# A change to a kernel

A Trainium2 kernel in raw Bass for eight cores. Each change is traced through the code before it is run; then its result is given, and at the end why.

## The inputs

From the reference program:

~~~python
kernel_name = 'mk_conv_attn_hybrid_d2_conv_nchw256_r2_8dfcd2'
~~~

The reference program's inputs, by name, type and shape, before any split over the cores:

~~~text
x: float32 [16, 128, 32, 32]
L0_conv_key_v_input_reduction: float32 [16, 128, 32, 32]
L0_conv_Wq: float32 [256, 128]
L0_conv_gq: float32 [256]
L0_conv_bq: float32 [256]
L0_conv_mq: float32 [256]
L0_conv_vq: float32 [256]
L0_conv_Wkv: float32 [32, 128]
L0_conv_gkv: float32 [32]
L0_conv_bkv: float32 [32]
L0_conv_mkv: float32 [32]
L0_conv_vkv: float32 [32]
L0_conv_Wp: float32 [128, 256]
L0_conv_gp: float32 [128]
L0_conv_bp: float32 [128]
L0_conv_mp: float32 [128]
L0_conv_vp: float32 [128]
L1_attn_ln_a_g: float32 [4, 128]
L1_attn_ln_a_b: float32 [4, 128]
L1_attn_Wq: float32 [4, 128, 256]
L1_attn_Wk: float32 [4, 128, 256]
L1_attn_Wv: float32 [4, 128, 256]
L1_attn_Wg: float32 [4, 128, 24]
L1_attn_Wo: float32 [4, 256, 128]
L1_attn_ln_f_g: float32 [2, 128]
L1_attn_ln_f_b: float32 [2, 128]
L1_attn_W1: float32 [2, 128, 256]
L1_attn_b1: float32 [2, 256]
L1_attn_W2: float32 [2, 256, 128]
L1_attn_b2: float32 [2, 128]
L1_ffn_router_w: float32 [8, 128]
L1_ffn_w1: float32 [8, 128, 128]
L1_ffn_b1: float32 [8, 128]
L1_ffn_w2: float32 [8, 128, 128]
L1_ffn_b2: float32 [8, 128]
~~~

## The kernel

This version passes the check below. Parts that the changes do not touch are left out, as marked.

~~~python
from contextlib import ExitStack
import concourse.bass as bass
import concourse.mybir as mybir
import numpy as np
F32 = mybir.dt.float32
BF16 = mybir.dt.bfloat16
F32R = mybir.dt.float32r
U32 = mybir.dt.uint32
ALU = mybir.AluOpType
ACT = mybir.ActivationFunctionType
AX = mybir.AxisListType
P = 128
CORES = 8
BATCH, C, TOK = 16, 128, 1024
IMAGES = BATCH // CORES
H, DH = 8, 32
# ... lines 17 to 21 left out
HC = P // DH
CH = H // HC
LAYERS, FFNS = 4, 2
FF = 2 * C
EXPERTS = 8
# ... lines 27 to 32 left out
LNG = WO + CH * C
LNB = LNG + 1
# ... lines 35 to 37 left out
FLNG = FB1 + CH
FLNB = FLNG + 1
# ... lines 40 to 52 left out
def build(nc, x, constants, tri, iota8, nsa_w, ffn_w, conv_wq, conv_wp, conv_wkv, conv_bn,
          moe_w1, moe_w2, moe_rw, moe_b1, moe_b2, x1_store, out):
    ctx = ExitStack()
    with ctx:
# ... lines 57 to 67 left out
        identb = sb("identb", [P, P], BF16)
        maskb = sb("maskb", [P, HC * P], BF16)
# ... lines 70 to 132 left out
        def moments(dve, src, tiles, slots, before, measured=stats_ready, ready=moments_ready):
# ... lines 134 to 210 left out
        mw1 = own_flat[:, 0:EXPERTS * C].rearrange("p (e c) -> p e c", e=EXPERTS)
        mw2 = own_flat[:, EXPERTS * C:2 * EXPERTS * C].rearrange("p (e c) -> p e c", e=EXPERTS)
# ... lines 213 to 247 left out
        def loads_and_spills(sp):
            for dst, src in ((bn[:], conv_bn), (const[:], constants[:, 0:2 * P]), (cwq_in, conv_wq.rearrange("(a p) c -> p a c", p=P)),
                             (cwp_in, conv_wp), (cwkv_in, conv_wkv)):
                sp.dma_start(dst, src).then_inc(weights_in, 16)
            sp.dma_start(xins[0], x[0]).then_inc(x_in[0], 16)
            for dst, src in ((mask_in, constants[:, C_MASK:C_MASK + HC * P]), (tri_in, tri), (iota[:], iota8)):
                sp.dma_start(dst, src).then_inc(masks_in, 16)
            sp.dma_start(xins[1], x[1]).then_inc(x_in[1], 16)
            for dst, src in ((w[:], nsa_w[:, 0:2, :]), (f_all[:], ffn_w), (mrw[:], moe_rw), (mb1[:], moe_b1), (mb2[:], moe_b2)):
                sp.dma_start(dst, src).then_inc(layer_weights_in, 16)
            for b in range(IMAGES):
                sp.wait_ge(x1_ready, G * (b + 1))
                sp.dma_start(x1_store[b], x1s[b]).then_inc(x1_spilled, 16)
        def fold_act(act):
            act.wait_ge(weights_in, 16 * FOLD_LOADS)
            nc.scalar.activation(identb[:], ident, ACT.Copy).then_inc(const_ready, 1)
# ... lines 264 to 270 left out
            nc.scalar.activation(maskb[:], mask_in, ACT.Copy)
            nc.scalar.activation(e_top[:], ident[:, 0:1], ACT.Exp, scale=0.0)
            nc.scalar.activation(trib[:], tri_in, ACT.Copy)
            nc.scalar.activation(not_first[:], ident[:, 0:1], ACT.Copy, scale=-1.0, bias=1.0)
# ... lines 275 to 289 left out
        def fold_pe(pe):
# ... lines 291 to 298 left out
            for a in range(CH):
                nc.tensor.matmul(ps[0:BIAS_PARTS, 3, a * P:(a + 1) * P], off_parts[:, :, a], identb[:], start=True, stop=True)
            nc.tensor.matmul(ps[0:BIAS_PARTS, 4, 0:C], off_parts[:, :, 2], identb[:], start=True, stop=True).then_inc(folded_t, 1)
        def fold_variance(dve):
            dve.wait_ge(weights_in, 16 * FOLD_LOADS)
            for lo, n, v in ((0, 2, VQ), (2, 1, VP), (3, 1, VKV)):
                ins = nc.vector.tensor_scalar(bn_var[:, lo:lo + n], bn[:, v:v + n], BN_EPS, None, ALU.add)
# ... lines 306 to 334 left out
        def group_statistics(dve, b):
# ... lines 336 to 342 left out
            nc.vector.scalar_tensor_tensor(gsum[:, 1:2], gmv[:, 0:1], gmv[:, 0:1], gmv[:, 1:2],
                                           ALU.mult, ALU.add).then_inc(gsum_ready, 1)
        def group_variance(dve, b):
# ... lines 346 to 350 left out
            nc.vector.scalar_tensor_tensor(gvar[:], gmom[:, 1:2], LN_EPS, gvar[:], ALU.add,
# ... lines 352 to 359 left out
        def conv_softmax(dve, b):
# ... lines 361 to 376 left out
            for a in range(pairs):
# ... lines 378 to 381 left out
                nc.vector.tensor_reduce(totals, rows, AX.X, ALU.add).then_inc(q_total, 1)
# ... lines 383 to 424 left out
        def convolutions_pool(pool):
# ... lines 426 to 431 left out
            for b in range(IMAGES):
# ... lines 433 to 438 left out
                for g in range(G):
                    some = slice(R * g, R * (g + 1))
                    pool.wait_ge(conv_moments, R * (G * b + g + 1))
                    nc.gpsimd.tensor_scalar(var_both[:, 0, some], mv[:, some, 1], LN_EPS, None, ALU.add)
                    nc.gpsimd.tensor_scalar(var_both[:, 1, some], mv[:, some, 1], 1 + LN_EPS, LN_EPS ** 2, ALU.mult,
                                            ALU.add).then_inc(conv_veps, 1)
# ... lines 445 to 512 left out
        def convolutions_act(act):
            fold_act(act)
            for b in range(IMAGES):
                for a in range(2):
                    act.wait_ge(kv_ps, 2 * b + a + 1)
                    nc.scalar.activation(kv_c[:, a * BANK:(a + 1) * BANK], ps[0:2 * DH, a, :], ACT.Identity,
                                         bias=bn_off[0:2 * DH, 3:4], scale=bn_inv[0:2 * DH, 3:4]).then_inc(kv_ready, 1)
                act.wait_ge(kmax_ready, b + 1)
                nc.scalar.activation(kv_c[0:DH, :], kv_c[0:DH, :], ACT.Exp, bias=kmax[:, 0:1]).then_inc(kexp_ready, 1)
# ... lines 522 to 555 left out
        own_ready = sem("own_ready")
# ... lines 557 to 595 left out
        experts_loaded = sem("experts_loaded")
# ... lines 597 to 623 left out
        up = big_a
# ... lines 625 to 636 left out
        SEGS = LAYERS * IMAGES * G
        PER = R * CH
        UNITS = SEGS * PER
        TILES = SEGS * R
# ... lines 641 to 657 left out
        def fht_side(seg):
            return (seg + 1) % G if seg + 1 < SEGS else seg % G
# ... lines 660 to 670 left out
        for k in range(SEGS):
            nxt = PER * (k + 1)
            last = k == SEGS - 1
            places = [(UNITS, LAST_TAIL + n) for n in range(len(TAIL))] if last else [(nxt + n, place) for n, place in TAIL]
# ... lines 675 to 685 left out
        for k in range(1, SEGS):
# ... lines 687 to 690 left out
        for s in range(UNITS + 1):
            now, parts = s < UNITS, range(unit(s)[1] + 1)
# ... lines 693 to 696 left out
        for n in range(len(TAIL)):
            X_ORDER = X_ORDER + jobs_at(UNITS, LAST_TAIL + n)
        X_USE = {key: n for n, key in enumerate(X_ORDER)}
        X_BANK = [XBANK + n % XBANKS if n < STEADY else XBANK + 2 + n % 2 for n in range(len(X_ORDER))]
        def used_before(n, bank):
            return max([m for m in range(n) if X_BANK[m] == bank], default=None)
        X_AFTER = [used_before(n, bank) for n, bank in enumerate(X_BANK)]
        LAST_KV = [max([(name, k, r) for name in ("qk", "vg") for r in range(R)], key=X_USE.get) for k in range(SEGS)]
# ... lines 705 to 727 left out
        CHUNKS_BEFORE = [sum(unit(v)[1] + 1 for v in range(u)) for u in range(UNITS + 1)]
# ... lines 729 to 734 left out
        WEIGHTED = [sum(weight_steps(m) for m in range(n)) for n in range(TILES + 1)]
        def terms_count(tile):
            return R + tile % R + 2 + (tile % R == 0)
        TERMED = [sum(2 + (m % R == 0) for m in range(n)) for n in range(TILES + 1)]
# ... lines 739 to 741 left out
        for k in range(SEGS):
            g = k % G
            slot = 0
            for r in OWN_ORDER:
                t, n = R * g + max(r, 0), max(r, 0) + 1
                q = q_tok[:, t, :].rearrange("p (h d) -> p h d", h=H).unsqueeze(1).broadcast_to([P, n, H, DH])
                if r == BEFORE:
                    keys, dst = kv_prev[:, g, 0, :].rearrange("p (h d) -> p h d", h=H).unsqueeze(1), lw[:, t, :, 0].unsqueeze(1)
                else:
                    keys, dst = kv[:, g, 0:n, 0, :].rearrange("p j (h d) -> p j h d", h=H), lg[:, t, :, 0:n].rearrange("p h j -> p j h")
                OWN_JOBS.append((r, n, slot, q, keys, dst))
                slot += n
        OWN_STEPS = R + 1
        def previous_loads(segs):
            return segs + segs // G
        NORMS = [("head", k) for k in range(G, GROUPS)]
        for k in range(SEGS):
            if has_ffn(k):
                NORMS.append(("ffn", k))
            if k + GROUPS < SEGS:
                NORMS.append(("head", k + GROUPS))
        FFN_NORMS = [k for what, k in NORMS if what == "ffn"]
        HEAD_NORMS = list(range(G, SEGS))
        UPDATES = [key for key in X_ORDER if key[0] in ("wo", "ff2")]
        UPDATES_PER_TAIL = 2
        def slots_of(seg):
            first = R * (seg % GROUPS)
# ... lines 769 to 776 stand in the diff
                  ("up", 1, 1), ("add", 0, 6), ("add", 0, 7), ("share", 1), ("gelu", 1, 1)]
        for m in range(1, GROUPS):
            more = m + 1 < GROUPS
            meanwhile = {0: [("bias", m)], 1: [("out", m - 1)]}
            if more:
                meanwhile[0] = meanwhile[0] + [("rows", m + 1)]
                meanwhile.update({2: [("norm", m + 1)], 3: [("channels", m + 1)], 4: [("logits", m + 1)], 5: [("route", m + 1)],
                                6: [("share", m + 1)]})
            for e in range(EXPERTS):
                FINISH += [("down", m, e)] + meanwhile.get(e, []) + [("add", m, e)]
                coming = (m, e + 2) if e + 2 < EXPERTS else (m + 1, e + 2 - EXPERTS)
                if coming[0] < GROUPS:
                    FINISH += [("up", *coming), ("gelu", *coming)]
        FINISH.append(("out", GROUPS - 1))
        ROWS_BANK, LOGITS_BANK, DOWN_BANK = KBANK, KBANK + 1, XBANK
        def group(g):
            return slice(R * g, R * (g + 1))
        CHANNEL_BANKS = (1,) + (ROWS_BANK,) * (GROUPS - 1)
        OUT_BANK = XBANK + 2
        def last_tail(n):
            return jobs_at(UNITS, LAST_TAIL + n)
        def hidden(seg):
            first = R * (seg % GROUPS)
            return xa[:, first:first + R, :].rearrange("p t c -> p (t c)")
        def by_gpsimd(u):
            return u // CH < TILES - 1
        def values_times_weights(engine, u):
            seg, g, r, a, t = unit(u)
            return engine.tensor_tensor(
                terms[:, u // CH % 2, a * P:(a + 1) * P, 0:R].rearrange("p (h d) j -> p h j d", h=HC),
                v_sel[:, u % VSLOTS, :].rearrange("p (h j d) -> p h j d", h=HC, j=R),
                pt[:, t, a * HC:(a + 1) * HC, R:2 * R].unsqueeze(3).broadcast_to([P, HC, R, DH]), ALU.mult)
# ... lines 809 to 815 stand in the diff
        def kv_whole(seg, a):
            return kv[:, seg % G, :, :, a * P:(a + 1) * P].rearrange("p j k (h d) -> p h (j k) d", h=HC)
        def kv_half(seg, part, a):
            return kv_part[:, seg % G, part, a * HC:(a + 1) * HC, :].rearrange("p h (x d) -> p h x d", d=DH)
        def low_part(eng, engine, seg, a, ready):
            eng.wait_ge(high_ready, CH * seg + a + 1)
            engine.tensor_tensor(kv_half(seg, 1, a), kv_whole(seg, a), kv_half(seg, 0, a).bitcast(F32),
                                 ALU.subtract).then_inc(ready, 1)
        def layers():
            with nc.Block() as block:
                @block.sync
                def _(sp):
                    loads_and_spills(sp)
                    def next_weights(i):
                        filled(sp, ("wo", GROUPS * i + GROUPS - 1, 0))
                        sp.dma_start(w[:, i % 2], nsa_w[:, (i + 2) % LAYERS, :]).then_inc(w_loaded, 16)
                        sp.wait_ge(w_loaded, 16 * (i + 1))
                    for k in range(SEGS):
                        g = k % G
                        evacuated(sp, max([("qk", k, R - 1), ("vg", k, R - 1)], key=X_USE.get))
                        sp.dma_start(kv_prev[1:P, g], kv[0:P - 1, g, R - 1]).then_inc(prev_in, 16)
                        if g:
                            sp.dma_start(kv_prev[0:1, g], kv[P - 1:P, g - 1, R - 1]).then_inc(prev_in, 16)
# ... lines 839 to 853 stand in the diff
                        b, g = divmod(m, G)
                        sp.wait_ge(outt_ready, m + 1)
                        sp.dma_start(out[b, :, g * BANK:(g + 1) * BANK], out_c[:, m * BANK:(m + 1) * BANK]).then_inc(out_stored, 16)
                @block.scalar
                def _(act):
                    def out(key, dst, src, func, last=True, **kw):
                        ins = nc.scalar.activation(dst, src, func, **kw)
                        if last:
                            ins.then_inc(act_out, 1)
                    def evacuate(key):
                        name, seg, n = key
                        g, cur = seg % G, weights_of(seg)
                        if name in DVE_KEYS:
                            return
                        bank = x_bank(key)
                        filled(act, key)
                        if name == "ht":
                            if seg % GROUPS == 0 and layer_of(seg) >= 2:
                                act.wait_ge(w_loaded, 16 * (layer_of(seg) - 1))
                            out(key, columns(g), bank.rearrange("c (r n) -> c r n", r=R), ACT.Identity,
                                bias=cur[:, LNB:LNB + 1], scale=cur[:, LNG:LNG + 1])
                        elif name == "fht":
                            f = f_all[:, ffn_of(seg)]
                            out(key, columns(fht_side(seg)), bank.rearrange("c (r n) -> c r n", r=R), ACT.Identity,
                                bias=f[:, FLNB:FLNB + 1], scale=f[:, FLNG:FLNG + 1])
                        elif name == "qt":
                            out(key, qT[:, n, g * BANK:(g + 1) * BANK], bank, ACT.Copy, scale=SCALE)
                        elif name == "kc":
                            if seg >= 2 * G:
                                act.wait_ge(s_ready, PER * (seg - g - G))
                            out(key, k_mean[:, seg // G % 2, :, g * P:(g + 1) * P], bank[:, 0:CH * P].rearrange("p (a n) -> p a n", a=CH),
                                ACT.Copy, scale=1.0 / R)
                        elif name == "vc":
                            out(key, vc[:, g * HD:(g + 1) * HD], bank[:, 0:HD], ACT.Copy, scale=1.0 / R)
                        elif name == "qk":
                            if seg >= G:
                                act.wait_ge(o_ready, R * (seg - 1))
                            out(key, q_tok[:, R * g + n, :], bank[:, 0:HD], ACT.Copy, last=False)
                            out(key, kv[:, g, n, 0, :], bank[:, HD:2 * HD], ACT.Copy)
                        elif name == "vg":
                            out(key, kv[:, g, n, 1, :], bank[:, 0:HD], ACT.Copy, last=False)
                            out(key, gates[:, R * g + n].rearrange("p a h -> p (a h)"), bank[:, HD:HD + 3 * H], ACT.Exp, scale=-1.0)
                        elif name == "ot":
                            out(key, oT[:, n, :], bank, ACT.Copy)
                        elif name == "ff1":
                            out(key, z_buf[:, n, :], bank, ACT.Identity, bias=f_all[:, ffn_of(seg), FB1 + n:FB1 + n + 1])
# ... lines 900 to 908 left out
                    def exponentials(s):
# ... lines 910 to 912 left out
                        for h in range(HC):
                            nc.scalar.activation(e_tok[:, s % 2, h, 0:n], score(s, h), ACT.Exp,
                                                 bias=max_of(s)[:, h:h + 1],
# ... lines 916 to 924 left out
                    for s in range(UNITS + 2):
                        seg, g, r, a, t = unit(s)
                        now = s < UNITS
                        q = s % PER
                        evacuate_all(s, 0)
                        if s % CH == 0 and 0 < s <= UNITS:
# ... lines 931 to 945 left out
                        if s + 1 < UNITS:
# ... lines 947 to 965 left out
                        if 1 <= s <= UNITS:
# ... lines 967 to 977 left out
                    for step, *of in FINISH:
# ... lines 979 to 981 left out
                        if step == "tail":
                            evacuate_all(UNITS, LAST_TAIL + of[0])
# ... lines 984 to 990 left out
                        elif step == "gelu":
# ... lines 992 to 996 left out
                            nc.scalar.activation(up[:, e % 2, columns_g], ps[:, k % 2, :], ACT.Gelu,
                                                 bias=mb1[:, e:e + 1]).then_inc(up_ready, 1)
# ... lines 999 to 1003 left out
                def _(pe):
# ... lines 1005 to 1009 left out
                    def project(key):
                        name, seg, n = key
                        g, cur = seg % G, weights_of(seg)
                        bank = free(key)
                        if name in ("ht", "fht"):
                            if name == "fht":
                                pe.wait_ge(normed, R * (FFN_NORMS.index(seg) + 1))
                            elif seg >= G:
                                pe.wait_ge(head_normed, R * (HEAD_NORMS.index(seg) + 1))
                            rows = hn[:, R * g:R * (g + 1)] if name == "fht" or seg < G else hn_head
                            for r in range(R):
                                last = nc.tensor.transpose(bank[:, r * P:(r + 1) * P], rows[:, r, :], ident)
                        elif name == "qt":
                            evacuated(pe, ("ht", seg, 0))
                            if seg % GROUPS == 0 and layer_of(seg) >= 2:
                                pe.wait_ge(w_loaded, 16 * (layer_of(seg) - 1))
                            last = nc.tensor.matmul(bank, cur[:, WQ + n * P:WQ + (n + 1) * P], columns(g), start=True, stop=True)
                        elif name == "kc":
                            pe.wait_ge(hm_ready, seg + 1)
                            for a in range(CH):
                                last = nc.tensor.matmul(bank[:, a * P:(a + 1) * P], cur[:, WK + a * P:WK + (a + 1) * P],
                                                        h_mean[:, g * P:(g + 1) * P], start=True, stop=True)
                        elif name == "vc":
                            last = nc.tensor.matmul(bank[:, 0:HD], h_mean[:, g * P:(g + 1) * P], cur[:, WV:WV + HD],
                                                    start=True, stop=True)
                        elif name == "qk":
                            t = R * g + n
                            evacuated(pe, ("qt", seg, 1))
                            for a in range(CH):
                                nc.tensor.transpose(bank[:, a * P:(a + 1) * P], qT[:, a, t * P:(t + 1) * P], ident)
                            last = nc.tensor.matmul(bank[:, HD:2 * HD], hT[:, tile_columns(t)], cur[:, WK:WK + HD], start=True, stop=True)
                        elif name == "vg":
# ... lines 1042 to 1049 stand in the diff
                        elif name == "wo":
                            evacuated(pe, ("ot", seg, CH - 1))
                            for r in range(R):
                                for a in range(CH):
                                    last = nc.tensor.matmul(bank[:, r * C:(r + 1) * C], oT[:, a, r * P:(r + 1) * P],
                                                            cur[:, WO + a * C:WO + (a + 1) * C], start=(a == 0), stop=(a == CH - 1))
                        elif name == "ff1":
                            evacuated(pe, ("fht", seg, 0))
                            last = nc.tensor.matmul(bank, f_all[:, ffn_of(seg), F1 + n * P:F1 + (n + 1) * P], columns(fht_side(seg)),
                                                    start=True, stop=True)
                        elif name == "ff2":
                            pe.wait_ge(leaky_ready, CH * (FFN_SEGS.index(seg) + 1))
                            for r in range(R):
                                for a in range(CH):
                                    last = nc.tensor.matmul(bank[:, r * C:(r + 1) * C], z_buf[:, a, r * P:(r + 1) * P],
                                                            f_all[:, ffn_of(seg), F2 + a * C:F2 + (a + 1) * C],
                                                            start=(a == 0), stop=(a == CH - 1))
                        last.then_inc(x_full, 1)
# ... lines 1068 to 1076 stand in the diff
                            if r == 0:
                                evacuated(pe, ("qt", seg, a))
                                evacuated(pe, ("kc", seg, 0))
                            if u:
                                pe.wait_ge(exp_ready, HC * u)
                        else:
                            pe.wait_ge(first_pair, u + 1)
                        n = (g + 1) * P
                        for h in range(2 * pair, 2 * pair + 2):
                            rows = slice(h * DH, (h + 1) * DH)
                            last = nc.tensor.matmul(score(u, h), qT[rows, a, t * P:(t + 1) * P], k_mean[rows, seg // G % 2, a, 0:n],
                                                    start=pair == 0, stop=False)
                        if pair == 0:
                            last.then_inc(first_pair, 1)
                        else:
                            for b in range(2):
                                masked = ps[:, b, :].rearrange("p (k x) -> p k x", k=PAIRS)[:, :, g * P:n]
                                last = nc.tensor.matmul(masked, identb[:], maskb[:, 0:PAIRS * P].rearrange("p (k x) -> p k x", k=PAIRS),
                                                        start=False, stop=True)
                            last.then_inc(s_ready, 1)
                    def score_pairs(u):
                        for pair in range(PAIRS):
                            score_pair(u, pair)
                    def gather(u):
                        seg, g, r, a, t = unit(u)
                        evacuated(pe, ("hot", u, g))
# ... lines 1103 to 1133 left out
                    for s in range(UNITS + 1):
                        seg, g, r, a, t = unit(s)
                        now = s < UNITS
                        ahead = s + 1 < UNITS
# ... lines 1138 to 1179 left out
                    for step, *of in FINISH:
                        m = of[0] if of else 0
                        g = m % G
                        if step == "tail":
                            project_all(UNITS, LAST_TAIL + of[0])
                        elif step == "channels":
                            pe.wait_ge(row_normed, R * (m + 1))
                            if m == 0:
                                pe.wait_ge(exp_ready, HC * UNITS)
# ... lines 1189 to 1193 left out
                        elif step == "logits":
# ... lines 1195 to 1197 left out
                            else:
                                pe.wait_ge(kdot_ready, UNITS)
                                pe.wait_ge(v_out, UNITS)
# ... lines 1201 to 1209 left out
                        elif step == "bias":
# ... lines 1211 to 1217 left out
                        elif step == "up":
                            e = of[1]
                            k = EXPERTS * m + e
                            if k == 0:
                                pe.wait_ge(experts_loaded, 32)
# ... lines 1223 to 1226 left out
                            nc.tensor.matmul(ps[:, k % 2, :], mw1[:, e, :], columns(g), start=True, stop=True).then_inc(up_ps, 1)
                        elif step == "down":
# ... lines 1229 to 1231 left out
                            if k == 0:
                                for bank in (DOWN_BANK, DOWN_BANK + 1):
                                    read_out(pe, X_ORDER[used_before(len(X_ORDER), bank)])
                            if k >= 2:
                                pe.wait_ge(down_used, R * (k - 1))
                            for r in range(R):
                                lo = g * BANK + r * P
                                last = nc.tensor.matmul(ps[:, DOWN_BANK + k % 2, r * C:(r + 1) * C], up[:, e % 2, lo:lo + P], mw2[:, e, :],
# ... lines 1240 to 1251 left out
                def _(pool):
                    def own_products(seg, jobs):
                        for k in [OWN_STEPS * seg + job for job in jobs]:
                            r, n, slot, q, keys, dst = OWN_JOBS[k]
                            if seg:
                                pool.wait_ge(own_ready, k - OWN_STEPS + 1)
# ... lines 1258 to 1265 left out
                    def norm(what, seg):
# ... lines 1267 to 1270 left out
                        nc.gpsimd.tensor_scalar(veps[:, some], mv[:, some, 1], LN_EPS, None, ALU.add).then_inc(veps_ready, 1)
# ... lines 1272 to 1283 left out
                    def ffn_offset(seg):
                        rows = xa[:, slots_of(seg)[0]:slots_of(seg)[-1] + 1, :]
                        pool.wait_ge(normed, R * (FFN_NORMS.index(seg) + 1))
                        nc.gpsimd.tensor_tensor(rows, rows, f_all[:, ffn_of(seg), FB2:FB2 + C].unsqueeze(1).broadcast_to([P, R, C]),
                                                ALU.add).then_inc(offset_ready, 1)
# ... lines 1289 to 1302 left out
                    def chained(sem, count, ins):
                        ins.then_inc(sem, 1)
                        pool.wait_ge(sem, count)
                    def open_gates(seg):
# ... lines 1307 to 1309 left out
                        nc.gpsimd.tensor_scalar(some, some, 1.0, None, ALU.add).then_inc(gates_ready, 1)
# ... lines 1311 to 1334 left out
                    def own_block_total(seg):
# ... lines 1336 to 1340 left out
                        chained(total_step, 2 * seg + 2, nc.gpsimd.tensor_tensor(total, total, own_exp[:, g, 0], ALU.add))
# ... lines 1342 to 1354 left out
                    def weights(tile):
# ... lines 1356 to 1365 left out
                        if r == R - 1:
# ... lines 1367 to 1371 left out
                            chained(weight_step, step + 2, nc.gpsimd.tensor_tensor(
                                pt[:, t, :, 0:R], pt[:, t, :, 0:R], own_w[:].unsqueeze(2).broadcast_to([P, H, R]), ALU.add))
# ... lines 1374 to 1379 left out
                        if r:
                            last = nc.gpsimd.tensor_tensor(pt[:, t, :, r - 1:r + 1], pt[:, t, :, r - 1:r + 1], pw[:, t], ALU.add)
                        else:
                            last = nc.gpsimd.tensor_tensor(pt[:, t, :, 0], pt[:, t, :, 0], pw[:, t, :, 1], ALU.add)
# ... lines 1384 to 1399 left out
                            nc.gpsimd.tensor_tensor(
                                buf[:, :, n].rearrange("p (h d) -> p h d", h=H),
                                kv_prev[:, g, 1, :].rearrange("p (h d) -> p h d", h=H),
                                pw[:, t, :, 0].unsqueeze(2).broadcast_to([P, H, DH]), ALU.mult).then_inc(term_ready, 1)
                            n += 1
                        blocks_term(tile, n)
                    def row_norm(m):
                        pool.wait_ge(row_moments, R * (m + 1))
                        nc.gpsimd.tensor_scalar(veps[:, group(m)], mv[:, group(m), 1], LN_EPS, None, ALU.add).then_inc(row_veps, 1)
                        pool.wait_ge(row_veps, m + 1)
                        nc.gpsimd.tensor_tensor(rstd[:, group(m)], veps[:, group(m)], minus_half[:, group(m)], ALU.pow).then_inc(row_rstd, 1)
                    convolutions_pool(pool)
                    pool.wait_ge(layer_weights_in, 16 * LATE_LOADS)
                    pool.wait_ge(const_ready, CONST_READY)
                    own_products(0, range(3))
                    open_gates(0)
                    window_less(0, 0)
                    selection_less(0)
                    for tile in range(TILES):
                        seg, r = divmod(tile, R)
                        ahead = seg + 1 < SEGS
                        if r < 2:
                            own_products(seg, [3 + r])
                        if r == R - 1:
                            if ahead:
                                own_products(seg + 1, range(3))
# ... lines 1426 to 1432 stand in the diff
                            window_less(seg, 1)
                            own_arguments(seg)
                        if r == R - 1 and ahead:
                            open_gates(seg + 1)
                            window_less(seg + 1, 0)
                        if tile + 1 < TILES:
                            selection_less(tile + 1)
                        if tile == 0:
                            for k in range(G, GROUPS):
                                norm("head", k)
                        if r == 0 and seg:
                            if has_ffn(seg - 1):
                                norm("ffn", seg - 1)
                                ffn_norm(seg - 1)
                                ffn_offset(seg - 1)
                            elif seg - 1 + GROUPS < SEGS:
                                norm("head", seg - 1 + GROUPS)
                        if r == R - 1:
                            if seg and has_ffn(seg - 1) and seg - 1 + GROUPS < SEGS:
                                norm("head", seg - 1 + GROUPS)
                            if seg + G < SEGS:
                                head_norm(seg + G)
                    def gap_exponential(m):
                        some = group(m % G)
                        pool.wait_ge(gap_ready, m + 1)
                        nc.gpsimd.tensor_tensor(gap[:, some], euler[:, some], gap[:, some], ALU.pow).then_inc(gap_exp, 1)
                    for step, *of in FINISH:
                        if step == "route":
                            gap_exponential(of[0])
                        elif step == "norm_ffn":
                            norm("ffn", SEGS - 1)
                            ffn_norm(SEGS - 1)
                            ffn_offset(SEGS - 1)
# ... lines 1466 to 1468 left out
                def _(dve):
# ... lines 1470 to 1475 left out
                    def block_mean(seg):
                        evacuated(dve, ("ht", seg, 0))
                        g = seg % G
                        nc.vector.tensor_reduce(h_mean[:, g * P:(g + 1) * P],
                                                hT[:].rearrange("c (r n) -> c n r", r=R)[:, g * P:(g + 1) * P, :],
                                                AX.X, ALU.add).then_inc(hm_ready, 1)
                    def largest(u):
                        if u < UNITS:
                            dve.wait_ge(s_ready, u + 1)
                            nc.vector.tensor_reduce(max_of(u).rearrange("p (k b) -> p k b", k=PAIRS), scores(u), AX.X, ALU.max, negate=True).then_inc(negmax_ready, 1)
# ... lines 1486 to 1499 left out
                    def selected_scores(u):
                        seg, g, r, a, t = unit(u)
                        dve.wait_ge(kdot_ready, u + 1)
                        nc.vector.tensor_reduce(lg[:, t, a * HC:(a + 1) * HC, R:2 * R], prod[:, u % 2], AX.X, ALU.add).then_inc(sel_ready, 1)
# ... lines 1504 to 1506 left out
                    def hide_first(tile):
                        seg, g, r, t = local(tile)
                        dve.wait_ge(sel_ready, CH * (tile + 1))
                        if g == 0:
                            nc.vector.tensor_scalar(lg[:, t, :, R:2 * R], lg[:, t, :, R:2 * R], first_mask[:, 0:1], None,
                                                    ALU.add).then_inc(masked_ready, 1)
                    def selection_max(tile):
# ... lines 1514 to 1516 left out
                        dve.wait_ge(own_ready, OWN_STEPS * seg + OWN_ORDER.index(r) + 1)
# ... lines 1518 to 1520 left out
                    def selection_sum(tile):
                        dve.wait_ge(sel_exp, tile + 1)
                        nc.vector.tensor_reduce(sums[:, local(tile)[3], 1, :], ex[:, tile % 2], AX.X, ALU.add).then_inc(sel_sum, 1)
                    def selected_values(u):
                        dve.wait_ge(weight_step, WEIGHTED[TILES])
# ... lines 1526 to 1531 left out
                    def add_terms(tile):
# ... lines 1533 to 1540 left out
                        nc.vector.tensor_reduce(o_tok[:, r, :], terms[:, tile % 2, :, 0:terms_count(tile)],
                                                AX.X, ALU.add).then_inc(o_ready, 1)
                    def own_scores(seg, jobs):
                        for k in [OWN_STEPS * seg + job for job in jobs]:
                            _, n, slot, _, _, dst = OWN_JOBS[k]
                            dve.wait_ge(own_mul, k + 1)
                            nc.vector.tensor_reduce(dst, own_prod[:, slot:slot + n].rearrange("p j (h d) -> p j h d", h=H),
                                                    AX.X, ALU.add).then_inc(own_ready, 1)
                    def own_block_score(seg):
                        g = seg % G
                        dve.wait_ge(own_ready, OWN_STEPS * (seg + 1))
                        nc.vector.tensor_reduce(neg_last[:, g, 0], lg[:, R * g + R - 1, :, 0:R], AX.X, ALU.add).then_inc(mean_step, 1)
# ... lines 1553 to 1559 left out
                    def window_max(seg, half):
                        g = seg % G
                        dve.wait_ge(own_ready, OWN_STEPS * seg + (3 if half == 0 else OWN_STEPS))
                        for r in (2 * half, 2 * half + 1):
                            t = R * g + r
                            if r == 0:
                                before = seg + (seg + 1) // G
                                nc.vector.tensor_reduce(lw[:, t, :, 1], own_prod[:, 0].rearrange("p (h d) -> p h d", h=H), AX.X,
                                                        ALU.add).then_inc(win_first, 1)
                                if g == 0:
                                    nc.vector.tensor_scalar(lw[:, t, :, 0], lw[:, t, :, 0], first_mask[:, 0:1], None,
                                                            ALU.add).then_inc(win_first, 1)
# ... lines 1572 to 1574 left out
                    def window_sum(seg, half):
                        lo = R * (seg % G) + 2 * half
                        dve.wait_ge(win_exp, 2 * seg + half + 1)
                        nc.vector.tensor_reduce(sums[:, lo:lo + 2, 2, :], lw[:, lo:lo + 2], AX.X, ALU.add).then_inc(win_sum, 1)
                    def add_to_residual(key):
# ... lines 1580 to 1583 left out
                        nc.vector.tensor_tensor(hidden(seg), x_bank(key), hidden(seg), ALU.add).then_inc(xa_ready, 1)
# ... lines 1585 to 1588 left out
                    def leaky(seg):
# ... lines 1590 to 1593 left out
                    def expert_rows(m):
                        some = group(m)
                        dve.wait_ge(x1_back, 16 * (m // G + 1))
                        dve.wait_ge(xa_ready, UPDATES.index(("ff2", SEGS - GROUPS + m, 0)) + 1)
                        link(nc.vector.tensor_tensor(x2[:, some], x2[:, some], xa[:, some], ALU.add))
                        for t in slots_of(m):
                            nc.vector.bn_stats(stats[:, t, :], x2[:, t, :]).then_inc(row_stats, 1)
                        for t in slots_of(m):
                            dve.wait_ge(row_stats, t + 1)
                            nc.vector.bn_aggr(mv[:, t, :], stats[:, t, :]).then_inc(row_moments, 1)
                    def expert_norm(m):
# ... lines 1605 to 1611 left out
                        link(nc.vector.tensor_tensor(x2[:, group(m)], x2[:, group(m)], hn2[:, group(m % G)], ALU.add))
                    def route(m):
# ... lines 1614 to 1632 left out
                        dve.wait_ge(gap_exp, m + 1)
                        link(nc.vector.tensor_scalar(share0[:, some], gap[:, some], 1.0, None, ALU.add))
                        link(nc.vector.reciprocal(share0[:, some], share0[:, some]))
                        link(nc.vector.tensor_tensor(share1[:, some], gap[:, some], share0[:, some], ALU.mult))
                        for part, pick in ((share0, pick0), (share1, pick1)):
                            ins = nc.vector.tensor_tensor(pick[:, some], pick[:, some],
                                                          part[:, some].unsqueeze(2).broadcast_to([P, R, EXPERTS]), ALU.mult)
                        link(ins)
                        nc.vector.tensor_tensor(share[:, some], pick0[:, some], pick1[:, some], ALU.add).then_inc(share_ready, 1)
                        dve.wait_ge(share_ready, m + 1)
                    convolutions_dve(dve)
                    dve.wait_ge(const_ready, CONST_READY)
                    x1_moments(dve, IMAGES - 1, 0)
                    x1_rows(dve, IMAGES - 1, 0)
                    x1_moments(dve, IMAGES - 1, 1)
                    block_mean(0)
                    x1_rows(dve, IMAGES - 1, 1)
                    dve.wait_ge(conv_normed, CONV_ROWS[1])
                    largest(0)
                    for k in range(G, GROUPS):
                        moments(dve, xa, slots_of(k), slots_of(k), R * NORMS.index(("head", k)))
                    for s in range(UNITS + 4):
                        now = s < UNITS
                        seg, q = s // PER, s % PER
                        tail = seg - 1 if now and seg >= 1 else None
                        ahead = seg + 1 if now and seg + 1 < SEGS else None
# ... lines 1659 to 1668 stand in the diff
                        if s % CH and s >= 5:
                            add_terms((s - 5) // CH)
                        if q == 5 and ahead is not None:
                            block_mean(ahead)
                        if q == 7 and ffn:
                            leaky(tail)
                        if now:
                            if WHOLE_UNITS[seg % G] <= q < WHOLE_UNITS[seg % G] + CH:
                                low_part(dve, nc.vector, seg, q - WHOLE_UNITS[seg % G], low_ready)
                            if q == 2:
                                own_scores(seg, range(3))
                                window_max(seg, 0)
                            if q == 4:
                                own_scores(seg, [3])
                            if q == 6:
                                own_scores(seg, [4])
                                own_block_score(seg)
                                window_max(seg, 1)
                        if tail is not None:
                            if q == 4:
                                add_to_residual(("wo", tail, 0))
                        if s % CH and 3 <= s <= UNITS + 1:
                            tile = (s - 3) // CH
                            if tile % CH == 0:
                                window_sum(tile // R, tile % R // 2)
                            selection_sum(tile)
                        if 1 <= s <= UNITS:
                            selected_products(s - 1)
                            selected_scores(s - 1)
                        if s % CH and 3 <= s <= UNITS + 1:
                            reciprocals((s - 3) // CH)
                        if s % CH == 0 and 2 <= s <= UNITS:
# ... lines 1701 to 1709 stand in the diff
                        m = of[0] if of else 0
                        if step == "tail":
                            for key in last_tail(of[0]):
                                if key in UPDATES:
                                    add_to_residual(key)
                        elif step == "leaky":
                            leaky(SEGS - 1)
                        elif step == "rows":
                            expert_rows(m)
                        elif step == "norm":
                            expert_norm(m)
                        elif step == "route":
                            route(m)
                        elif step == "bias":
                            dve.wait_ge(b2_ps, m + 1)
                            rows = x2[:, group(m)].rearrange("p t c -> p (t c)")
                            nc.vector.tensor_tensor(rows, ps[:, LOGITS_BANK, :], rows, ALU.add).then_inc(acc_ready, 1)
                        elif step == "add":
                            e = of[1]
                            k = EXPERTS * m + e
                            dve.wait_ge(down_ps, k + 1)
                            dve.wait_ge(acc_ready, m + 1)
                            for r in range(R):
                                t, at = R * (m % G) + r, R * m + r
                                if e:
                                    dve.wait_ge(down_used, R * (k - 1) + r + 1)
                                nc.vector.scalar_tensor_tensor(x2[:, at, :], ps[:, DOWN_BANK + k % 2, r * C:(r + 1) * C], share[:, t, e:e + 1],
                                                               x2[:, at, :], ALU.mult, ALU.add).then_inc(down_used, 1)
            fresh()
        layers()
        with nc.Block() as block:
            @block.sync
            def _(sp):
                sp.wait_ge(out_stored, 16 * IMAGES * G)
# ... lines 1744 to 1755 left out
def kernel(**inputs):
# ... lines 1757 to 1782 left out
    shared = {
# ... lines 1784 to 1787 left out
        "moe_w1": mo("w1"), "moe_w2": mo("w2"), "moe_rw": mo("router_w").T,
# ... lines 1789 to 1800 left out
~~~

## The check

Each version is built for the chip and then run in the instruction-level simulator with its race detector on. The run must end, and the outputs must be finite and agree with the reference within bounds. A version can fail by a data race, a semaphore race, a deadlock, NaN or inf, wrong values, a read of memory that it has not written, or a refusal by the build. The simulator fills memory that was never written with NaN and refuses most reads of bytes that still belong to an earlier tile.

## Change 1, to the kernel above

~~~diff
--- before.py
+++ after.py
@@ -769,8 +769,8 @@
             return range(first, first + R)
         FINISH = [("channels", 0), ("up", 0, 0), ("up", 0, 1), ("logits", 0), ("gelu", 0, 0), ("gelu", 0, 1),
                   ("down", 0, 0), ("up", 0, 2), ("tail", 0), ("route", 0), ("tail", 1), ("share", 0), ("down", 0, 1), ("gelu", 0, 2),
-                  ("norm_ffn",), ("bias", 0), ("up", 0, 3), ("tail", 2), ("add", 0, 0), ("tail", 3), ("tail", 4), ("gelu", 0, 3),
-                  ("down", 0, 2), ("up", 0, 4), ("add", 0, 1), ("leaky",), ("down", 0, 3), ("up", 0, 5), ("gelu", 0, 4),
+                  ("norm_ffn",), ("bias", 0), ("up", 0, 3), ("add", 0, 0), ("gelu", 0, 3),
+                  ("down", 0, 2), ("up", 0, 4), ("add", 0, 1), ("tail", 2), ("tail", 3), ("tail", 4), ("leaky",), ("down", 0, 3), ("up", 0, 5), ("gelu", 0, 4),
                   ("add", 0, 2), ("rows", 1), ("add", 0, 3), ("tail", 5), ("gelu", 0, 5), ("norm", 1), ("down", 0, 4), ("up", 0, 6),
                   ("down", 0, 5), ("up", 0, 7), ("add", 0, 4), ("channels", 1), ("gelu", 0, 6), ("logits", 1),
                   ("add", 0, 5), ("gelu", 0, 7), ("down", 0, 6), ("up", 1, 0), ("route", 1), ("gelu", 1, 0), ("down", 0, 7),
@@ -809,7 +809,6 @@
         def values_used(eng, units):
             eng.wait_ge(vdot_pool, units)
         PARTS = 2
-        WARM = (6, 10)
         WHOLE_UNITS = (2 * CH, CH)
         def gathered_whole(u):
             return u % PER < WHOLE_UNITS[unit(u)[1]]
@@ -839,15 +838,16 @@
                         sp.wait_ge(prev_in, 16 * previous_loads(k + 1))
                         if k % GROUPS == 1 and 1 <= k // GROUPS < LAYERS - 1:
                             next_weights(k // GROUPS - 1)
-                    sp.wait_ge(own_ready, OWN_STEPS * SEGS)
-                    sp.dma_start(mw1, moe_w1.rearrange("e d f -> d e f")).then_inc(experts_loaded, 16)
-                    sp.dma_start(mw2, moe_w2.rearrange("e f d -> f e d")).then_inc(experts_loaded, 16)
                     sp.wait_ge(x1_spilled, 16 * IMAGES)
                     for b in range(IMAGES):
                         sp.wait_ge(kdot_ready, UNITS - PER * (IMAGES - 1 - b))
                         if b:
                             sp.wait_ge(x1_back, 16 * b)
                         sp.dma_start(x2[:, T * b:T * (b + 1)], x1_store[b]).then_inc(x1_back, 16)
+                        if b == 0:
+                            sp.wait_ge(own_ready, OWN_STEPS * SEGS)
+                            sp.dma_start(mw1, moe_w1.rearrange("e d f -> d e f")).then_inc(experts_loaded, 16)
+                            sp.dma_start(mw2, moe_w2.rearrange("e f d -> f e d")).then_inc(experts_loaded, 16)
                     sp.wait_ge(experts_loaded, 32)
                     sp.wait_ge(x1_back, 16 * IMAGES)
                     for m in range(GROUPS):
@@ -1042,8 +1042,6 @@
                             last = nc.tensor.matmul(bank[:, 0:HD + 3 * H], hT[:, tile_columns(R * g + n)], cur[:, WV:WV + HD + 3 * H],
                                                     start=True, stop=True)
                         elif name == "ot":
-                            if n == 0:
-                                keep_warm(bank, WARM[g])
                             pe.wait_ge(o_ready, R * (seg + 1))
                             for r in range(R):
                                 last = nc.tensor.transpose(bank[:, r * P:(r + 1) * P], o_tok[:, r, n * P:(n + 1) * P], ident)
@@ -1068,9 +1066,6 @@
                     def project_all(u, place):
                         for key in jobs_at(u, place):
                             project(key)
-                    def keep_warm(bank, count):
-                        for n in range(count):
-                            nc.tensor.matmul(bank, identb[:], maskb[:], start=True, stop=True)
                     def score_pair(u, pair):
                         seg, g, r, a, t = unit(u)
                         if pair == 0:
@@ -1426,7 +1421,7 @@
                             own_block_total(seg)
                         gate(tile)
                         weights(tile)
-                        if tile == TILES - 2:
+                        if tile == TILES - 3:
                             row_norm(0)
                         terms_of(tile)
                         if r == 1:
@@ -1659,10 +1654,10 @@
                         ffn = tail is not None and has_ffn(tail)
                         if q == 0 and G <= seg <= SEGS and has_ffn(seg - 2) and s <= UNITS:
                             add_to_residual(("ff2", seg - 2, 0))
-                        largest(s + 1)
                         if now:
                             candidates(s, 0)
                             candidates(s, 1)
+                        largest(s + 1)
                         if s == UNITS + 2:
                             selected_values(UNITS - 2)
                             selected_values(UNITS - 1)
@@ -1701,9 +1696,9 @@
                             tile = (s - 2) // CH
                             hide_first(tile)
                             selection_max(tile)
+                        if s == UNITS - 4:
+                            expert_rows(0)
                         if s == UNITS - 1:
-                            expert_rows(0)
-                        if s == UNITS:
                             evacuated(dve, ("e", UNITS - 2, G - 1))
                             expert_norm(0)
                     for step, *of in FINISH:
~~~

### Trace

1. The hunks in order.
 a. `FINISH`: tails 2, 3 and 4 move behind `("add", 0, 1)`. This touches the `up`/`down` banks, the X banks, `up` and `x2`.
 b. `WARM` is deleted.
 c. SP: the `x2` load for image 0 now comes before the `own_ready` wait and the `mw1`/`mw2` loads.
 d. The `keep_warm` call in "ot" and its definition are deleted (one X bank).
 e. Pool: `row_norm(0)` moves from tile `TILES - 2` to `TILES - 3` (`row_moments`, `veps`, `rstd` slots 0 to 3).
 f. DVE: `largest(s + 1)` moves behind `candidates(s, 0/1)`.
 g. DVE: `expert_rows(0)` moves from s = UNITS-1 to UNITS-4; `expert_norm(0)` with its `evacuated` wait moves from UNITS to UNITS-1.

2. Sizes: CH = 2 and LAYERS = 4. With 512-column banks, G = 2 and R = 4, so GROUPS = 4, SEGS = 16, PER = 8, UNITS = 128 and TILES = 64. The moved points are DVE s = 124 and 127, and Pool tile 61.

3. Hunk a, bank side. Late tail jobs use `XBANK + 2 + n % 2`, while down uses `DOWN_BANK + k % 2`, that is XBANK and XBANK+1. Up uses banks 0 and 1. The moved tails therefore share no bank with the steps they now follow, provided they are past STEADY, whose value is left out.

4. Hunk a, can an engine list now wait in a circle? On PE: up(0,3), down(0,2), up(0,4), tails, down(0,3). down(0,2) has k = 2 and waits `down_used >= 4`, which is add(0,0); DVE has that before any moved tail. gelu(0,3) precedes the tails on ACT and needs up(0,3), earlier on PE. add(0,1) needs `down_ps >= 2`, and down(0,1) is earlier still. down(0,3) needs gelu(0,3) and add(0,1), both placed ahead of the tails. "leaky" still follows tail 4, and tail 5 (after it) is untouched. Pool's list has only route, norm_ffn and rows among these, in unchanged order. No new edge points backwards.

5. Hunk a, buffers. gelu(0,3) writes `up[:, 1]`, which gelu(0,1) already wrote earlier. The fht tail writes `columns(fht_side(15))`; `seg % G` gives 1. The up steps of group 0 read `columns(0)`. channels(1), which targets columns(1), still follows tail 5. Clean.

6. Hunks b and d. The removed matmuls wrote `bank`, which `free(key)` had already acquired. They carried no increment. The transposes that follow, behind `pe.wait_ge(o_ready, R * (seg + 1))`, write the whole bank. No wait belonged to the removed block, and the printed lines hold no other use of `WARM` or `keep_warm`.

7. Hunk c, deadlock question. DVE at s = 124 waits `x1_back >= 16`. `own_ready` reaches 5 * 16 = 80 only at DVE s = 126 (`own_scores(seg, [4])` at q == 6). Had the SP wait stayed first, s = 124 would wait for s = 126. The new order issues the image 0 load after `kdot_ready >= 120` only. `selected_products(119)` runs at DVE s = 120, so the count is met before s = 124. SP's earlier waits concern segment 15's key evacuation, the kv_prev loads and the spills. The keys must be ready for segment 15's own products; `own_scores(15, range(3))` at s = 122 consumes those already. Closed.

8. Hunk c, data question: is the `x2[:, 0:8]` memory still in use between kdot 120 and own_ready 80? The allocation of `x2` is left out. The bound 120 = UNITS - PER is the end of segment 14, and 128 for image 1 is the end of segment 15; those are the points at which each half's tile-indexed query rows die. If `x2` shares `q_tok`, the g = 0 half is last read by kdot unit 119 and by Pool's `own_products(14, [4])`. DVE waited for that product through `own_mul` at s = 118, before unit 119, so `kdot_ready >= 120` orders both. The visible bound fits; sharing with anything longer-lived is not printed.

9. Hunk c, the expert loads. `mw1`/`mw2` still follow `own_ready >= 80`, and PE still waits `experts_loaded >= 32`. Both experts DMAs need the full 32, so two in flight on one semaphore do no harm. `x1_back` for image 1 still waits 16 first, so a partial count cannot be mistaken.

10. Hunk g, `expert_rows(0)` at s = 124. It waits `xa_ready` for ("ff2", 12, 0). `add_to_residual(("ff2", seg - 2, 0))` for seg 14 runs at s = 112. Met. It touches `stats` and `mv` slots 0 to 3; the FFN norm of segment 14 uses slots 8 to 11 and of segment 15 slots 12 to 15. No overlap.

11. Hunk e. Pool at tile 61 runs `weights(61)` and then waits `row_moments >= 4`. Does DVE up to the end of s = 124 need anything Pool issues later? At s = 123, `add_terms(59)` needs terms of tile 59, and `selection_sum(60)` needs the Pool subtraction issued at tile 59. At s = 124, `own_scores(15, [3])` needs the product issued at Pool tile 60. None is behind `row_norm(0)`. At s = 125, `add_terms(60)` and the selection of tile 61 rest on Pool tile 60. At s = 126, job 4's product comes at the start of tile 61, before `row_norm(0)`. Closed by `if r < 2: own_products(seg, [3 + r])`.

12. Hunk g, `expert_norm(0)` at s = 127. `row_rstd` comes from Pool tile 61, whose weights should need `reciprocals(61)`, DVE s = 125. Met. The evacuation wait names ("e", 126, 1). Exponentials of unit 126 need `largest(126)`, DVE s = 125. Could ACT stand, before that evacuation, at something DVE issues only after? The tile 63 selection needs `selection_max(63)` at DVE s = 128, and ACT's odd-step block would reach it at s = 129. An evacuation placed at ACT step 126 or 127 precedes it. `leaky(14)` and `candidates(127)` stand earlier in DVE's s = 127. The table giving the "e" place (lines 693 to 696) is left out, as is the place of ff2(14), which DVE drains at s = 128; this is the residual risk.

13. What protects `hn2` at 127? The same wait moved along. Unit 126 uses `e_tok[:, 0]` and unit 127 slot 1, so a slot 0 overlay would be dead once e(126) is evacuated. The overlay itself is not printed.

14. Hunk f. `candidates(s)` now precedes `largest(s + 1)`. It logically consumes exponentials of unit s, which need `largest(s)`, issued at s - 1 (unit 0 before the loop). PE's scores of s + 1 wait `exp_ready` and nothing from candidates, so `s_ready` still arrives. ACT's exponentials of s + 1 are now held until candidates(s) is issued, which only adds order on `e_tok`. PE's overwrite of the score banks still passes through `exp_ready`, hence through `negmax_ready`. A circle would need candidates(s) to wait on ACT work after exponentials(s + 1); its body is left out and nothing printed suggests it.

15. Weighing. No printed line yields a fault. The three coupled moves (SP order, `expert_rows`, `row_norm`) agree with each other. The riskiest new access is the earlier image 0 write of `x2`, held by `sp.wait_ge(kdot_ready, UNITS - PER * (IMAGES - 1 - b))`; next is the "e" wait at s = 127, as a possible deadlock. The forecast is a pass.

Verdict before the run: it passes the check (chance of passing: 82 in 100).

### Result

The version passed the check. It also gave the right result on a Trainium2 chip.

## Why change 1 passed

A near version deadlocked:

~~~text
DeadlockException: Deadlock detected!
simulate(): machine quiescent with 21 timeline(s) still parked — deadlock:
  core 0 I-11158: parked on SemWait { wait: SyncWait { sync_type: semaphore, id: 178, ant_name: Some("hot0_ready"), wait_mode: sem_ge_imm, wait_value: Some(187), wait_reg: None }, receive_overhead_ns: 29 }
  core 0 I-134: parked on SemWait { wait: SyncWait { sync_type: semaphore, id: 164, ant_name: Some("own_ready"), wait_mode: sem_ge_imm, wait_value: Some(80), wait_reg: None }, receive_overhead_ns: 0 }
[cut]
~~~

From that version to this one:

~~~diff
--- before.py
+++ after.py
@@ -839,7 +839,4 @@
                         if k % GROUPS == 1 and 1 <= k // GROUPS < LAYERS - 1:
                             next_weights(k // GROUPS - 1)
-                    sp.wait_ge(own_ready, OWN_STEPS * SEGS)
-                    sp.dma_start(mw1, moe_w1.rearrange("e d f -> d e f")).then_inc(experts_loaded, 16)
-                    sp.dma_start(mw2, moe_w2.rearrange("e f d -> f e d")).then_inc(experts_loaded, 16)
                     sp.wait_ge(x1_spilled, 16 * IMAGES)
                     for b in range(IMAGES):
@@ -848,4 +845,8 @@
                             sp.wait_ge(x1_back, 16 * b)
                         sp.dma_start(x2[:, T * b:T * (b + 1)], x1_store[b]).then_inc(x1_back, 16)
+                        if b == 0:
+                            sp.wait_ge(own_ready, OWN_STEPS * SEGS)
+                            sp.dma_start(mw1, moe_w1.rearrange("e d f -> d e f")).then_inc(experts_loaded, 16)
+                            sp.dma_start(mw2, moe_w2.rearrange("e f d -> f e d")).then_inc(experts_loaded, 16)
                     sp.wait_ge(experts_loaded, 32)
                     sp.wait_ge(x1_back, 16 * IMAGES)
~~~

The place most easily broken is the coupling of DVE and SP. `expert_rows(0)` now runs at s = `UNITS - 4` and waits `x1_back` for image 0. DVE raises `own_ready` to its full 80 only later, at s = 126, through `own_scores(seg, [4])` at q == 6. Whatever feeds `x1_back` for image 0 must therefore not stand behind the full `own_ready` count on SP.

The near version kept `sp.wait_ge(own_ready, OWN_STEPS * SEGS)` and the two expert loads ahead of the loop that loads `x2`. Its message shows I-134 parked on `own_ready` at 80, the count of that wait. The parked list is cut, so DVE's own park on `x1_back` is not printed; that it is the other half of the circle follows from the code. I-11158, parked on `hot0_ready` at 187, is likely an engine further downstream.

In the passing version the image 0 load needs `x1_spilled` and `kdot_ready >= 120`, a count that DVE itself waits for in `selected_scores(119)` at s = 120, before s = 124. The `own_ready` wait moves inside `if b == 0:`, after that load is issued, and still stands ahead of the writes of `mw1` and `mw2`. The rule comes from the code: a wait placed on an in-order queue must not need work that lies behind the result it delays.

The trace in hindsight. The forecast was right. Step 7 decided it: it named the circle that the near version met, s = 124 waiting on a count raised at s = 126, and closed it by the new SP order. The pass settles, for the simulator, the doubts of steps 8, 12, 13 and 14: the sharing of `x2`, the place of ("e", 126, 1), the overlay of `hn2`, and the body of `candidates`. Those steps, and the STEADY remark in step 3, rested on lines left out. The right result on the chip is one further run of the same version.

To carry over. When a consumer is moved earlier in one engine's program, list the waits ahead of its producer on the producer's queue and check that none needs a count which the consumer's engine raises only after the moved point.
